# A change to a kernel

A Trainium2 kernel in raw Bass. Each change is traced through the code before it is run; then its result is given, and at the end why.

## The inputs

From the reference program:

~~~python
kernel_name = 'mk_seq_postln_d1_jaxref_r4_49c945'
_drawn_inputs = setup_inputs
def setup_inputs(seed: int=0):
    np.random.seed(seed)
    _w = jnp.asarray
    def _L0_attn_setup():
        import jax, jax.numpy as jnp
        import numpy as np
        DIM_MODEL = 512
        DQK = 64
        DV = 64
        NUM_HEADS = 32
        NUM_GROUPS = 8
        H_PER_G = NUM_HEADS // NUM_GROUPS
        ROPE_THETA = 10000.0
        RMS_EPS = 1e-06
        def _rope(x):
            d = x.shape[-1]
            s = x.shape[-2]
            inv_freq = 1.0 / ROPE_THETA ** (jnp.arange(0, d, 2, dtype=jnp.float32) / d)
            ang = jnp.arange(s, dtype=jnp.float32)[:, None] * inv_freq[None, :]
            cos, sin = (jnp.cos(ang), jnp.sin(ang))
            x1, x2 = (x[..., :d // 2], x[..., d // 2:])
            return jnp.concatenate([x1 * cos - x2 * sin, x2 * cos + x1 * sin], axis=-1)
        key = jax.random.key(seed)
        k1, k2, k3 = jax.random.split(key, 3)
        b, s = (2, 512)
        concat = NUM_HEADS * DQK + NUM_GROUPS * (DQK + DV)
        x = jax.random.normal(k1, (b, s, DIM_MODEL), dtype=jnp.float32)
        w_in = jax.random.normal(k2, (concat, DIM_MODEL), dtype=jnp.float32) * DIM_MODEL ** (-0.5)
        w_out = jax.random.normal(k3, (DIM_MODEL, NUM_HEADS * DV), dtype=jnp.float32) * (NUM_HEADS * DV) ** (-0.5)
        rms_w = jnp.ones((DIM_MODEL,), dtype=jnp.float32)
        return {'x': x, 'w_in': w_in, 'w_out': w_out, 'rms_w': rms_w}
    _L0_attn_in = _L0_attn_setup()
    def _L0_ffn_setup():
        import jax, jax.numpy as jnp
        import numpy as np
        def ternary_quantize(t, threshold, scale):
            return jnp.where(t > threshold, scale, jnp.where(t < -threshold, -scale, 0.0)).astype(t.dtype)
        key = jax.random.key(seed)
        k1, k2, k3 = jax.random.split(key, 3)
        B, S, D = (4, 1024, 512)
        x = jax.random.normal(k1, (B, S, D), dtype=jnp.float32)
        weight = jax.random.normal(k2, (D, D), dtype=jnp.float32) * 0.02
        rram_variation = jax.random.normal(k3, (D, D), dtype=jnp.float32) * 0.05
        return {'x': x, 'weight': weight, 'rram_variation': rram_variation}
    _L0_ffn_in = _L0_ffn_setup()
    _d = {'L0_attn_x': _L0_attn_in['x'], 'L0_attn_w_in': _L0_attn_in['w_in'], 'L0_attn_w_out': _L0_attn_in['w_out'], 'L0_attn_rms_w': _L0_attn_in['rms_w'], 'L0_ffn_weight': _L0_ffn_in['weight'], 'L0_ffn_rram_variation': _L0_ffn_in['rram_variation']}
    _x0 = _d['L0_attn_x']
    _d['L0_attn_x'] = jax.random.normal(jax.random.fold_in(jax.random.key(seed), 1), (2, 1024, 512), dtype=_x0.dtype)
    del _x0
    return _d
def setup_inputs(seed=0):
    import zlib
    import numpy as np
    out = dict(_drawn_inputs(seed))
    spreads = {'L0_attn_rms_w': (1.0, 0.2)}
    factors = {}
    for name, (base, spread) in spreads.items():
        noise = np.random.default_rng([zlib.crc32(name.encode()), seed]).standard_normal(out[name].shape)
        drawn = base * np.exp(spread * noise) if base else spread * noise
        out[name] = jnp.asarray(drawn.astype(out[name].dtype))
    for name, factor in factors.items():
        out[name] = (out[name] * factor).astype(out[name].dtype)
    return out
~~~

## The kernel

This version passes the check below. Parts that the changes do not touch are left out, as marked.

~~~python
from contextlib import ExitStack
import concourse.bass as bass
from concourse import mybir
F32 = mybir.dt.float32
F32R = mybir.dt.float32r
BF16 = mybir.dt.bfloat16
ALU = mybir.AluOpType
ACT = mybir.ActivationFunctionType
AX_X = mybir.AxisListType.X
P = 128
DH = 64
NG = 8
HG = 4
BANK = 512
MASKED = -1e30
ROPE_THETA = 10000.0
RMS_EPS = 1e-6
LN_EPS = 1e-5
TH_X, SC_X = 0.33, 0.5
TH_W, SC_W = 0.2, 0.6
NT = 8
HALF = NT // 2
CHUNKS = 12
UNITS = NT * (NT + 1) // 2
BODY = 2 * UNITS
KEYS = NT * P
P_SLOTS = 15
P_BASE = (0, 1, 3, 7, 0, 9, 0, 7)
PLACE = (1, 2, 0)
SCORED = (0, 4, 8, 12, 16, 24, 32, 40, 48)
P_AFTER = ((-1, 6), (-1, 6), (-1, 6), (-1, 7), (0, 2), (0, 3), (0, 4), (0, 5))
X_KINDS = ("pj", "vt", "op", "norm", "tern", "ffn")
RING = 2
STEPS = 8
FIRST_TILES = 8
POOL_TILES = 14
def first_unit(s):
    return s * (s + 1) // 2
def score_steps(s):
    if s < HALF:
        return [(h, 0) for h in range(HG)]
    return [(h, c) for pair in (0, 2) for c in range(2) for h in (pair, pair + 1)]
def k_slots(b, half):
    return 0 if half else HALF + HALF * (b % 2)
def swaps(n):
    return sum(32 if m % 3 == 0 else 64 for m in range(n, -1, -2))
class Plan:
    def __init__(self, slots, units):
        self.units = units
        self.ahead = [[] for _ in range(slots)]
        self.behind = [[] for _ in range(slots)]
    def number(self):
        self.x = {}
        for u in range(len(self.ahead)):
            for e in self.ahead[u] + self.behind[u]:
                if e[0] in X_KINDS:
                    self.x[e] = len(self.x)
        return self
FIRST = (
    ('xn', 0), ('sq', 0), ('xn', 1), ('xn', 2), ('norm', 0), ('w', 0), ('xn', 3), ('norm', 1), ('w', 1), ('w', 2),
    ('norm', 2), ('norm', 3), ('w', 3), ('xn', 4), ('xn', 5), ('sq', 1), ('pj', 2, 0, 2), ('sw', 2, 0, 2),
    ('ro', 2, 0, 2), ('consts',), ('pj', 2, 0, 0), ('norm', 4), ('hl', 2, 0, 2), ('sw', 2, 0, 0), ('pj', 2, 0, 1),
    ('vt', 2, 0), ('ro', 2, 0, 0), ('xn', 6), ('norm', 5), ('sw', 2, 0, 1), ('xn', 7), ('hl', 2, 0, 0),
    ('ro', 2, 0, 1), ('sc', 2, 0, 0, 0), ('sc', 2, 0, 1, 0), ('norm', 6), ('hl', 2, 0, 1), ('norm', 7),
    ('ex', 2, 0, 0), ('ex', 2, 0, 1), ('sc', 2, 0, 2, 0), ('sc', 2, 0, 3, 0), ('ex', 2, 0, 2), ('ex', 2, 0, 3),
    ('sc', 2, 1, 0, 0), ('sc', 2, 1, 1, 0), ('sc', 2, 1, 2, 0), ('sc', 2, 1, 3, 0), ('rc', 2, 0), ('rc', 2, 1),
    ('rs', 2, 0), ('ex', 2, 1, 0), ('rs', 2, 1), ('ex', 2, 1, 1), ('ex', 2, 1, 2), ('ex', 2, 1, 3)
)
OPENING = dict(
    SCORES=(
# ... lines 71 to 85 left out
    PROJECT=(
# ... lines 87 to 92 left out
    SQUARES=(0, 3),
    NORMS=(
        (20, 24), (26, 34), (36, 41), (42, 44), (49, 57), (65, 97), (107, 136), (151, 167)
    ),
    W_OUT=(10, 20),
    LOAD=213,
    W_IN=(296, 296, 300, 300),
    OUTPUT=(
# ... lines 101 to 104 left out
MIDDLE = dict(
    SCORES=(
# ... lines 107 to 121 left out
    PROJECT=(
# ... lines 123 to 127 left out
    W_OUT=(51, 51),
    LOAD=177,
    W_IN=(255, 260, 287, 294),
    OUTPUT=(
# ... lines 132 to 135 left out
FINAL = dict(
    SCORES=(
# ... lines 138 to 151 left out
    PROJECT=(
# ... lines 153 to 155 left out
    W_OUT=(29, 30),
    FFN_IN=(
        (254, 314), (322, 334), (344, 366), (374, 388)
    ),
    OUTPUT=(
# ... lines 161 to 164 left out
    LAYER=(
# ... lines 166 to 172 left out
def body_plan(opening, last):
    plan = Plan(BODY + (15 if last else 0), BODY)
    at_pass = OPENING if opening else FINAL if last else MIDDLE
    placed = []
    def put(at, e):
        placed.append((at, len(placed), e))
    for b, s in [(0, s) for s in range(2, NT)] + [(1, s) for s in range(NT)] + (
            [] if last else [(2, 0), (2, 1)]):
        scores, exps, norm, spread = at_pass["SCORES"][b * NT + s - 2]
        for at, (h, c) in zip(scores, score_steps(s)):
# ... lines 183 to 194 left out
        for n, at in enumerate(at_pass["SQUARES"]):
# ... lines 196 to 199 left out
    for c, at in enumerate(at_pass["W_OUT"]):
        put(at, ("wo", c))
    if not last:
        put(at_pass["LOAD"], ("lw",))
        for c, at in enumerate(at_pass["W_IN"]):
            put(at, ("w", c))
    else:
        for n, (loaded, turned) in enumerate(at_pass["FFN_IN"]):
            put(loaded, ("fl", n))
            put(turned, ("fw", n))
        for t in range(2 * NT):
            for kind, at in zip(("ln", "x1", "tn", "tern", "ffn", "res", "out"), at_pass["LAYER"][t]):
                put(at, (kind, t))
# ... lines 213 to 216 left out
        for kind, lag in zip(("oe", "on", "oh", "op"), at_pass["OUTPUT"][b * NT + s + 1]):
            put(STEPS * end + lag, (kind, b, s))
    for at, _, e in sorted(placed):
# ... lines 220 to 222 left out
def first_plan():
    plan = Plan(1, 0)
    plan.ahead[0] = list(FIRST)
    return plan.number()
def seq_block(nc, x, w_in, w_out, rms_w, ffn_w, ffn_r, cos, sin, ident_d, tri_d, row_d, out):
    B, S, D = x.shape
    TT = B * S // P
    KC = D // P
    QC = HG * DH
    WC = QC + 2 * DH
    NQ = NG * QC
    assert B == 2 and S == NT * P and D == BANK and WC <= BANK
    LAST = NG - 1
    first, opening = first_plan(), body_plan(True, False)
    middle, final = [body_plan(False, False) for _ in range(1, LAST)], body_plan(False, True)
    plans = [first, opening] + middle + [final]
    first.base, first.past = 0, None
    for past, plan in zip(plans, plans[1:]):
        plan.base, plan.past = past.base + len(past.x), past
    x_v = x.rearrange("b (t p) d -> p (b t) d", p=P)
    out_v = out.rearrange("b (t p) d -> p (b t) d", p=P)
    with ExitStack() as ctx:
        def sb(name, shape, dt=F32):
            return ctx.enter_context(nc.sbuf_tensor(name, shape, dt))
        def ps(name):
            return ctx.enter_context(nc.psum_tensor(name, [P, BANK], F32))
        def sem(name):
            return ctx.enter_context(nc.semaphore(name))
# ... lines 251 to 262 left out
        neg_half = sb("neg_half", [P, TT])
        raw = sb("raw", [P, 3, D])
        win_raw = raw[:, :, :].rearrange("p a d -> p (a d)").rearrange("p (k w) -> p k w", k=KC)
        wout_raw = raw[:, 0:2, :]
        win_hi = sb("win_hi", [P, KC, WC], F32R)
        win_lo = sb("win_lo", [P, KC, WC], F32R)
        wout_hi = sb("wout_hi", [P, 2, D], F32R)
        wout_lo = sb("wout_lo", [P, 2, D], F32R)
        flat = sb("flat", [P, 2, BANK])
        swapped = sb("swapped", [P, 2, BANK])
        q_t = sb("q_t", [P, HG, NT * P], F32R)
        k_t = sb("k_t", [P, 2, 12 * P], F32R)
        v_sb = sb("v_sb", [P, 2, NT, P], F32R)
        neg_max = sb("neg_max", [P, 4, HG])
        low_max = sb("low_max", [P, HG])
        total = sb("total", [P, 4, HG])
        prob = sb("prob", [P, P_SLOTS * BANK])
        prob_hi = sb("prob_hi", [P, 2, BANK], F32R)
        prob_lo = sb("prob_lo", [P, 2, BANK], F32R)
        o_low = sb("o_low", [DH, BANK])
        o_raw = sb("o_raw", [P, 2, P])
        recip = sb("recip", [P, 2, 32])
        turned = sb("turned", [P, 2, 32])
        spread = sb("spread", [P, 2, 2, P])
        o_hi = sb("o_hi", [P, 2, P], F32R)
# ... lines 288 to 292 left out
        s_ps = ctx.enter_context(nc.psum_tensor("s", [P, 2 * BANK], F32))
        t_ps = [ps("t0"), ps("t1")]
# ... lines 295 to 299 left out
        x_in = [sem(f"x_in{n}") for n in range(4)]
        x_tile_in = [sem(f"x_tile_in{n}") for n in range(4)]
        ffn_in = [sem(f"ffn_in{n}") for n in range(2)]
        win_in = sem("win_in")
        wout_in = sem("wout_in")
        consts_set = sem("consts_set")
        consts_cast = sem("consts_cast")
        ss_done = sem("ss_done")
        rstd_mid = sem("rstd_mid")
        rstd_done = sem("rstd_done")
        xn_done = sem("xn_done")
        y_hi_done = sem("y_hi_done")
        y_lo_done = sem("y_lo_done")
# ... lines 313 to 317 left out
        x_full = sem("x_full")
        win_hi_done = sem("win_hi_done")
        win_done = sem("win_done")
        wout_hi_done = sem("wout_hi_done")
        wout_done = sem("wout_done")
        flat_done = sem("flat_done")
        swapped_in = [sem(f"swapped_in{n}") for n in range(2)]
        products_done = sem("products_done")
        roped = sem("roped")
        parts_hi = sem("parts_hi")
        part_lo = sem("part_lo")
        parts_done = sem("parts_done")
        table_in = [sem(f"table_in{n}") for n in range(2)]
        v_hi_done = sem("v_hi_done")
        v_done = sem("v_done")
        sc_full = sem("sc_full")
        max_done = sem("max_done")
        ex_done = sem("ex_done")
        t_done = sem("t_done")
        recip_done = sem("recip_done")
        rows_done = sem("rows_done")
        row_in = [sem(f"row_in{n}") for n in range(2)]
        spread_in = [sem(f"spread_in{n}") for n in range(2)]
        prob_hi_done = sem("prob_hi_done")
        prob_lo_done = sem("prob_lo_done")
# ... lines 343 to 362 left out
        def wait(eng, s, g, per_pass, count):
            count += g * per_pass
            if count > met_counts.get((eng, s), 0):
                met_counts[eng, s] = count
                eng.wait_ge(s, count)
        def x_bank(plan, e):
            return x_ps[(plan.base + plan.x[e]) % RING]
        def wait_x_full(eng, plan, g, e):
            wait(eng, x_full, 0, 0, plan.base + plan.x[e] + 1)
            return x_bank(plan, e)
        def wait_x_free(eng, plan, g, e):
# ... lines 374 to 379 left out
            if kind == "pj":
                b, half, c = what
                wait(eng, flat_done, g, CHUNKS, chunk(b - back, half, c) + 1)
            elif kind == "vt":
                wait(eng, v_done, g, 4, 2 * (what[0] - back) + what[1] + 1)
            elif kind == "op":
                wait(eng, acc_done, g, 2 * NT, (what[0] - back) * NT + what[1] + 1)
            elif kind == "norm":
                eng.wait_ge(y_lo_done, what[0] + 1)
            elif kind == "tern":
                eng.wait_ge(xq_done, what[0] + 1)
            elif kind == "ffn":
                eng.wait_ge(x2_done, what[0] + 1)
        def chunk(b, half, c):
            return 3 * (2 * b + half) + PLACE[c]
        def scored(b, s, h=0, c=0):
            return b * SCORED[NT] + SCORED[s] + score_steps(s).index((h, c))
        STEPS_MADE = 2 * SCORED[NT]
        def unit_of(u):
            b, u = divmod(u, UNITS)
            s = max(s for s in range(NT) if first_unit(s) <= u)
            return b, s, u - first_unit(s)
        def over_bodies(eng, one):
            for g, plan in enumerate(plans, -1):
                one(g, plan)
        def scratch(n):
            return prob[:, n * BANK:(n + 1) * BANK]
        def tern_tile(t):
            return raw[:, t % 3, :]
        def xn_tile(t):
            return scratch(9 + t % 3) if t < FIRST_TILES else raw[:, 2, :]
        def prob_row(s, h):
            start, cols = P_BASE[s] * BANK, (s + 1) * P
            return prob[:, start + h * cols:start + (h + 1) * cols]
        def below(eng, t):
            if t < 3:
                eng.wait_ge(ffn_lo_done, KC)
            else:
                eng.wait_ge(xq_done, t - 2)
            eng.tensor_scalar(tern_tile(t), acc[:, t, :], -TH_X, None, ALU.is_lt).then_inc(below_done, 1)
        def xq_tile(t):
            return yt_hi[:, :, D + (t % 2) * P:D + (t % 2 + 1) * P]
        def q_half(half):
            return slice(half * BANK, (half + 1) * BANK)
        def k_half(b, half):
            return slice(k_slots(b, half) * P, (k_slots(b, half) + HALF) * P)
        @block.sync
        def _(sp):
            def load_x(n):
                sp.dma_start(acc[:, 4 * n:4 * n + 4, :], x_v[:, 4 * n:4 * n + 4, :]).then_inc(x_in[n], 16)
            def load_win(g):
                sp.dma_start(win_raw[:, :, :], w_in[g]).then_inc(win_in, 16)
            def load_wout(g):
                sp.dma_start(wout_raw[:, :, :], w_out[g]).then_inc(wout_in, 16)
# ... lines 434 to 445 left out
            def store(t):
                sp.wait_ge(out_done, t + 1)
                sp.dma_start(out_v[:, t, :], acc[:, t, :]).then_inc(stored, 16)
            def one(g, plan):
                for u in range(len(plan.ahead)):
                    for e in plan.ahead[u] + plan.behind[u]:
# ... lines 452 to 486 left out
                        elif e[0] == "fl":
                            n = e[1]
                            sp.wait_ge(wout_done, 2 * NG)
                            if n:
                                sp.wait_ge(ffn_w_done, n)
                            sp.dma_start(raw[:, 0, :], ffn_w[n * P:(n + 1) * P, :]).then_inc(ffn_in[0], 16)
                            sp.dma_start(raw[:, 1, :], ffn_r[n * P:(n + 1) * P, :]).then_inc(ffn_in[1], 16)
            over_bodies(sp, one)
            sp.wait_ge(stored, 16 * TT)
        @block.gpsimd
        def _(pool):
            pool.memset(recip[:, :, :], 0.0).then_inc(consts_set, 1)
            pool.memset(neg_half[:, :], -0.5).then_inc(consts_set, 1)
            pool.memset(mask[:, 0:KEYS - P], 0.0).then_inc(consts_set, 1)
            def inverse_std(n, t):
                inv = inv_std[:, n, t % 4:t % 4 + 1]
                pool.wait_ge(var_done[n], t + 1)
                if t >= 4:
                    pool.wait_ge((x1_done, out_done)[n], t - 3)
                pool.tensor_scalar(inv, moments[:, n, t % 4, 1:2], 1.0, LN_EPS, ALU.mult, ALU.add
                                   ).then_inc(inv_step[n], 1)
                pool.wait_ge(inv_step[n], t + 1)
                pool.tensor_tensor(inv, inv, neg_half[:, 0:1], ALU.pow).then_inc(inv_done[n], 1)
                pool.wait_ge(inv_done[n], t * 2 + 1)
                pool.tensor_scalar(shift[:, n, t % 4:t % 4 + 1], moments[:, n, t % 4, 0:1], inv, -1.0,
                                   ALU.mult, ALU.mult).then_inc(inv_done[n], 1)
            def pool_idle(g, e):
                kind, *what = e
                if kind == "ro":
                    wait(pool, roped, g, CHUNKS, chunk(*what) + 1)
                elif kind == "on":
                    wait(pool, o_t_done, g, 2 * NT, what[0] * NT + what[1] + 1)
                elif kind == "oh":
                    wait(pool, o_lo_done, g, 2 * NT, what[0] * NT + what[1] + 1)
                elif kind == "sq":
                    pool.wait_ge(rstd_done, what[0] + 1)
                elif kind == "fl":
# ... lines 524 to 527 left out
                    n = ("ln", "res").index(kind)
                    pool.wait_ge(inv_done[n], (what[0] + 1) * 2)
            def one(g, plan):
                before = None
                for u in range(len(plan.ahead)):
                    for e in plan.ahead[u] + plan.behind[u]:
                        if (e[0] not in ("ln", "res", "sq", "ro", "hl", "on", "oh", "fl", "x1")
                                or plan is first and e[0] in ("ro", "hl")):
                            continue
                        if e[0] == "fl":
                            n = e[1]
                            pool.wait_ge(ffn_in[0], 16 * (n + 1))
                            pool.wait_ge(ffn_in[1], 16 * (n + 1))
# ... lines 541 to 549 left out
                            pool.wait_ge(tern_step, 3 * n + 3)
                            pool.tensor_tensor(raw[:, 2, :], raw[:, 2, :], raw[:, 1, :], ALU.add).then_inc(ffn_w_done, 1)
                        elif e[0] == "x1":
                            t = e[1]
                            if t < POOL_TILES:
                                pool.wait_ge(x1_done, t + 1)
                                below(pool, t)
                        elif e[0] in ("ln", "res"):
                            inverse_std(("ln", "res").index(e[0]), e[1])
                        elif e[0] == "sq":
                            n = e[1]
                            some = slice(4 * n, 4 * n + 4)
                            pool.wait_ge(ss_done, 4 * n + 4)
                            pool.tensor_scalar(rstd[:, some], ss[:, some], 1.0 / D, RMS_EPS, ALU.mult, ALU.add
                                               ).then_inc(rstd_mid, 1)
                            pool.wait_ge(rstd_mid, n + 1)
# ... lines 566 to 617 left out
        def _(act):
            def move_ternary(t, bank):
                if t >= 2:
                    act.wait_ge(x2_done, t - 1)
                act.activation(xq_tile(t), bank[:, :].rearrange("p (k q) -> p k q", k=KC), ACT.Copy
                               ).then_inc(xq_done, 1)
            def normalise(n, t):
                act.wait_ge(inv_done[n], t * 2 + 2)
                act.activation(acc[:, t, :], acc[:, t, :], ACT.Identity, bias=shift[:, n, t % 4:t % 4 + 1],
                               scale=inv_std[:, n, t % 4:t % 4 + 1]).then_inc((x1_done, out_done)[n], 1)
            def one(g, plan):
                for u in range(len(plan.ahead)):
                    if u < plan.units:
                        wait(act, t_done, g, BODY, u + 1)
                        wait(act, pv_done, g, BODY, u - 1)
                        act.activation(prob_hi[:, u % 2, :], t_ps[u % 2][:, :], ACT.Copy).then_inc(prob_hi_done, 1)
                    for e in plan.ahead[u] + plan.behind[u]:
                        if e[0] == "tern":
                            move_ternary(e[1], wait_x_full(act, plan, g, e))
                        elif e[0] == "x1":
                            normalise(0, e[1])
                        elif e[0] == "out":
# ... lines 640 to 664 left out
                        elif e[0] == "w":
                            wait(act, win_in, g, 16, 32)
                            if plan is first:
                                act.wait_ge(rms_in, 16)
                            act.activation(win_hi[:, e[1], :], win_raw[:, e[1], :], ACT.Copy, scale=rms[:, e[1]:e[1] + 1]
                                           ).then_inc(win_hi_done, 1)
                        elif e[0] == "wo":
                            wait(act, wout_in, g, 16, 16)
                            if plan is not opening:
                                wait_x_full(act, plan, g, ("op", -1, NT - 1))
                            act.activation(wout_hi[:, e[1], :], wout_raw[:, e[1], :], ACT.Copy).then_inc(wout_hi_done, 1)
                        elif e[0] == "fw":
                            act.wait_ge(ffn_w_done, e[1] + 1)
                            act.activation(ffn_hi[:, e[1], :], raw[:, 2, :], ACT.Copy).then_inc(ffn_hi_done, 1)
                        elif e[0] == "pj":
                            _, b, half, c = e
                            n = chunk(b, half, c)
                            bank = wait_x_full(act, plan, g, e)
                            wait(act, parts_done, g, CHUNKS, n - 1)
                            if n % 3 == 2:
                                wait(act, v_hi_done, g, 4, 2 * b + half + 1)
                            act.activation(flat[:, n % 2, :], bank[:, :], ACT.Copy).then_inc(flat_done, 1)
                        elif e[0] == "hl":
                            _, b, half, c = e
                            n = chunk(b, half, c)
                            x, at = flat[:, n % 2, :], q_half(half)
                            wait(act, roped, g, CHUNKS, n + 1)
                            if c < 2:
                                wait(act, sc_full, g, STEPS_MADE, (b - 1) * SCORED[NT] + SCORED[HALF * (half + 1)])
                                act.activation(q_t[0:DH, 2 * c, at], x[0:DH, :], ACT.Copy)
                                act.activation(q_t[DH:P, 2 * c + 1, at], x[DH:P, :], ACT.Copy).then_inc(parts_hi, 1)
                            else:
                                wait(act, sc_full, g, STEPS_MADE, (b if half else b - 1) * SCORED[NT])
                                for rows in (slice(0, DH), slice(DH, P)):
                                    mm = act.activation(k_t[rows, 0, k_half(b, half)], x[0:DH, :], ACT.Copy)
# ... lines 700 to 714 left out
        def _(dve):
            def statistics(n, t):
                dve.bn_stats(stats[:, n, t % 4, :], acc[:, t, :]).then_inc(stat_done[n], 1)
            def moments_of(n, t):
                dve.wait_ge(stat_done[n], t + 1)
                if t >= 4:
                    dve.wait_ge(inv_done[n], (t - 3) * 2)
                dve.bn_aggr(moments[:, n, t % 4, :], stats[:, n, t % 4, :]).then_inc(var_done[n], 1)
            def ternary(t):
                if t >= POOL_TILES:
                    dve.wait_ge(x1_done, t + 1)
                    below(dve, t)
                dve.wait_ge(below_done, t + 1)
                dve.scalar_tensor_tensor(out=tern_tile(t), in0=acc[:, t, :], scalar=TH_X, in1=tern_tile(t),
                                         op0=ALU.is_gt, op1=ALU.subtract).then_inc(tern_done, 1)
            def residual(t, bank):
                dve.scalar_tensor_tensor(out=acc[:, t, :], in0=bank[:, :], scalar=SC_X, in1=acc[:, t, :],
                                         op0=ALU.mult, op1=ALU.add).then_inc(x2_done, 1)
            def one(g, plan):
                def events(some):
                    for e in some:
# ... lines 736 to 822 left out
                        elif e[0] == "w":
                            k = e[1]
                            wait(dve, win_hi_done, g, 4, 4 + k + 1)
                            dve.scalar_tensor_tensor(out=win_lo[:, k, :], in0=win_raw[:, k, :], scalar=rms[:, k:k + 1],
                                                     in1=win_hi[:, k, :].bitcast(F32), op0=ALU.mult, op1=ALU.subtract
                                                     ).then_inc(win_done, 1)
                        elif e[0] == "wo":
                            k = e[1]
                            wait(dve, wout_hi_done, g, 2, k + 1)
                            dve.tensor_tensor(wout_lo[:, k, :], wout_raw[:, k, :], wout_hi[:, k, :].bitcast(F32),
                                              ALU.subtract).then_inc(wout_done, 1)
                        elif e[0] == "fw":
                            n = e[1]
                            dve.wait_ge(ffn_hi_done, n + 1)
                            dve.tensor_tensor(ffn_lo[:, n, :], raw[:, 2, :], ffn_hi[:, n, :].bitcast(F32), ALU.subtract
                                              ).then_inc(ffn_lo_done, 1)
                        elif e[0] == "vt":
                            _, b, half = e
                            hh, some = 2 * b + half, slice(HALF * half, HALF * (half + 1))
                            v = wait_x_full(dve, plan, g, e)[:, :].rearrange("p (t d) -> p t d", t=HALF)[:, :, DH:P]
                            wait(dve, pv_done, g, BODY, (b - 1) * UNITS)
                            dve.tensor_copy(v_sb[:, b % 2, some, 0:DH], v).then_inc(v_hi_done, 1)
                            wait(dve, v_hi_done, g, 4, hh + 1)
                            dve.tensor_tensor(v_sb[:, b % 2, some, DH:P], v, v_sb[:, b % 2, some, 0:DH].bitcast(F32),
                                              ALU.subtract).then_inc(v_done, 1)
                        elif e[0] == "oe":
                            _, b, s = e
                            kk = b * NT + s
                            wait(dve, o_low_done, g, 2 * NT, kk + 1)
                            wait(dve, o_lo_done, g, 2 * NT, kk)
                            top = ot_ps[kk % 2][0:DH, :].rearrange("p (c a q) -> p a c q", c=2, a=2)
                            low = o_low[:, :].rearrange("p (c a q) -> p a c q", c=2, a=2)
                            dve.tensor_tensor(o_raw[0:DH, :, :], top[:, 0], low[:, 0], ALU.add)
                            dve.tensor_tensor(o_raw[DH:P, :, :], top[:, 1], low[:, 1], ALU.add).then_inc(o_raw_done, 1)
                        elif e[0] == "op":
                            _, b, s = e
# ... lines 859 to 861 left out
                            if plan is opening:
                                dve.scalar_tensor_tensor(out=tile, in0=tile, scalar=2.0, in1=bank[:, :], op0=ALU.mult,
                                                         op1=ALU.add).then_inc(acc_done, 1)
                            else:
                                dve.tensor_tensor(tile, tile, bank[:, :], ALU.add).then_inc(acc_done, 1)
                for u in range(len(plan.ahead)):
                    events(plan.ahead[u])
                    if u < plan.units:
                        wait(dve, prob_hi_done, g, BODY, u + 1)
                        wait(dve, pv_done, g, BODY, u - 1)
                        dve.tensor_tensor(prob_lo[:, u % 2, :], t_ps[u % 2][:, :], prob_hi[:, u % 2, :].bitcast(F32),
                                          ALU.subtract).then_inc(prob_lo_done, 1)
                    events(plan.behind[u])
            over_bodies(dve, one)
        @block.tensor
        def _(pe):
            pe.wait_ge(ident_in, 16)
            def turn_ternary(t, bank):
                pe.wait_ge(tern_done, t + 1)
                for c in range(KC):
                    mm = pe.transpose(bank[:, c * P:(c + 1) * P], tern_tile(t)[:, c * P:(c + 1) * P], ident[:, :])
                return mm
            def feed_forward(t, bank):
                pe.wait_ge(xq_done, t + 1)
                for c in range(KC):
                    for w in (ffn_hi, ffn_lo):
                        mm = pe.matmul(bank[:, :], xq_tile(t)[:, c, :], w[:, c, :], start=(c == 0 and w is ffn_hi),
                                       stop=(c == KC - 1 and w is ffn_lo))
                return mm
            def one(g, plan):
                def values(u):
                    b, s, j = unit_of(u)
                    k = b * NT + s
                    wait(pe, prob_hi_done, g, BODY, u + 1)
                    if j == 0:
                        wait(pe, o_raw_done, g, 2 * NT, k - 1)
                    values_t = v_sb[:, b % 2, j, :]
                    pe.matmul(ot_ps[k % 2][:, :], values_t, prob_hi[:, u % 2, :], start=(j == 0), stop=False)
                    wait(pe, prob_lo_done, g, BODY, u + 1)
                    pe.matmul(ot_ps[k % 2][:, :], values_t, prob_lo[:, u % 2, :], start=False, stop=(j == s)
                              ).then_inc(pv_done, 1)
                def events(some):
                    for e in some:
                        if e[0] in X_KINDS:
                            wait_x_free(pe, plan, g, e)
                            bank = x_bank(plan, e)
                        if e[0] == "tern":
                            turn_ternary(e[1], bank).then_inc(x_full, 1)
                        elif e[0] == "ffn":
                            if e[1] == 0:
                                pe.wait_ge(ffn_lo_done, KC)
                            feed_forward(e[1], bank).then_inc(x_full, 1)
                        elif e[0] == "norm":
                            t = e[1]
                            pe.wait_ge(xn_done, t + 1)
                            for k in range(KC):
                                mm = pe.transpose(bank[:, k * P:(k + 1) * P], xn_tile(t)[:, k * P:(k + 1) * P],
                                                  ident[:, :])
                            mm.then_inc(x_full, 1)
                        elif e[0] == "sc":
                            _, b, s, h, c = e
                            n = scored(b, s, h, c)
                            cols, off = min(BANK, (s + 1) * P - c * BANK), n % 2 * BANK
                            keys = k_slots(b, c) * P
                            wait(pe, parts_done, g, CHUNKS, chunk(b, s // HALF, h // 2) + 1)
                            wait(pe, max_done, g, STEPS_MADE, n - 1)
                            for part in range(2):
                                mm = pe.matmul(s_ps[:, off:off + cols], q_t[:, h, s * P:(s + 1) * P],
                                               k_t[:, part, keys:keys + cols], start=(part == 0), stop=(part == 1))
                            mm.then_inc(sc_full, 1)
                        elif e[0] == "pj":
                            _, b, half, c = e
                            wait(pe, win_done, g, 4, 8 if b == 2 else 4)
                            start = (b % 2) * NT + half * HALF
                            if plan is first or plan is opening and b < 2:
                                pe.wait_ge(y_lo_done, start + HALF)
                            at, some = slice(start * P, (start + HALF) * P), slice(c * P, (c + 1) * P)
                            for k in range(KC):
                                for n, (w, y) in enumerate(((win_hi, yt_hi), (win_hi, yt_lo), (win_lo, yt_hi))):
                                    mm = pe.matmul(bank[:, :], w[:, k, some], y[:, k, at],
                                                   start=(k == 0 and n == 0), stop=(k == KC - 1 and n == 2))
                            mm.then_inc(x_full, 1)
                        elif e[0] == "vt":
                            _, b, half = e
                            n = chunk(b, half, 2)
                            wait(pe, roped, g, CHUNKS, n + 1)
                            for i in range(HALF):
                                mm = pe.transpose(bank[:, i * P:(i + 1) * P], flat[:, n % 2, i * P:(i + 1) * P],
                                                  ident[:, :])
                            mm.then_inc(x_full, 1)
                        elif e[0] == "op":
                            _, b, s = e
                            wait(pe, wout_done, g, 2, 2 if b >= 0 else 0)
                            wait(pe, o_hi_done, g, 2 * NT, b * NT + s + 1)
                            wait(pe, o_lo_done, g, 2 * NT, b * NT + s + 1)
                            for c in range(2):
                                for n, (o, w) in enumerate(((o_hi, wout_hi), (o_hi, wout_lo), (o_lo, wout_hi))):
                                    mm = pe.matmul(bank[:, :], o[:, c, :], w[:, c, :], start=(c == 0 and n == 0),
                                                   stop=(c == 1 and n == 2))
                            mm.then_inc(x_full, 1)
# ... lines 962 to 979 left out
_INS = ["L0_attn_x", "L0_attn_w_in", "L0_attn_w_out", "L0_attn_rms_w", "L0_ffn_weight", "L0_ffn_rram_variation"]
def shape_constants(seq):
# ... lines 982 to 988 left out
    return {
        "cos_dram": np.ascontiguousarray(np.tile(cos.T, (4, 1))),
        "sin_dram": np.ascontiguousarray(np.tile(np.concatenate([-sin.T, sin.T], 0), (2, 1))),
        "ident_dram": np.eye(P, dtype=f), "tri_dram": later,
    }
def weight_layout(w_in, w_out):
    import numpy as np
    width = w_in.shape[1]
    k_from, v_from = NG * HG * DH, NG * (HG + 1) * DH
    q, k, v = (some.reshape(NG, -1, width) for some in (w_in[:k_from], w_in[k_from:v_from], w_in[v_from:]))
    rows = np.concatenate([q, k, v], 1)
    return {
        "L0_attn_w_in": np.ascontiguousarray(rows.reshape(NG, rows.shape[1], -1, P).transpose(0, 3, 2, 1)),
        "L0_attn_w_out": np.ascontiguousarray(w_out.T.reshape(NG, -1, P, w_out.shape[0]).transpose(0, 2, 1, 3)),
    }
def kernel(**inputs):
# ... lines 1005 to 1015 left out
    args = [nc.dram_tensor(n, a.shape, mybir.dt.from_np(a.dtype), kind="ExternalInput").ap() for n, a in arrays.items()]
    args.append(nc.dram_tensor("recip_rows", [2, HG, P], F32).ap())
    args.append(nc.dram_tensor("out", shape, F32, kind="ExternalOutput").ap())
# ... lines 1019 to 1021 left out
~~~

## The check

Each version is built for the chip and then run in the instruction-level simulator with its race detector on. The run must end, and the outputs must be finite and agree with the reference within bounds. A version can fail by a data race, a semaphore race, a deadlock, NaN or inf, wrong values, a read of memory that it has not written, or a refusal by the build. The simulator fills memory that was never written with NaN and refuses most reads of bytes that still belong to an earlier tile.

## Change 1, to the kernel above

~~~diff
--- before.py
+++ after.py
@@ -4,6 +4,7 @@
 F32 = mybir.dt.float32
 F32R = mybir.dt.float32r
 BF16 = mybir.dt.bfloat16
+F16 = mybir.dt.float16
 ALU = mybir.AluOpType
 ACT = mybir.ActivationFunctionType
 AX_X = mybir.AxisListType.X
@@ -18,6 +19,9 @@
 LN_EPS = 1e-5
 TH_X, SC_X = 0.33, 0.5
 TH_W, SC_W = 0.2, 0.6
+P_SCALE = 2.0 ** 14
+V_SCALE = 2.0 ** 11
+TINY = 1e-35
 NT = 8
 HALF = NT // 2
 CHUNKS = 12
@@ -29,7 +33,7 @@
 PLACE = (1, 2, 0)
 SCORED = (0, 4, 8, 12, 16, 24, 32, 40, 48)
 P_AFTER = ((-1, 6), (-1, 6), (-1, 6), (-1, 7), (0, 2), (0, 3), (0, 4), (0, 5))
-X_KINDS = ("pj", "vt", "op", "norm", "tern", "ffn")
+X_KINDS = ("pj", "vt", "op", "norm", "tern", "ffn", "nv")
 RING = 2
 STEPS = 8
 FIRST_TILES = 8
@@ -58,7 +62,7 @@
         return self
 FIRST = (
     ('xn', 0), ('sq', 0), ('xn', 1), ('xn', 2), ('norm', 0), ('w', 0), ('xn', 3), ('norm', 1), ('w', 1), ('w', 2),
-    ('norm', 2), ('norm', 3), ('w', 3), ('xn', 4), ('xn', 5), ('sq', 1), ('pj', 2, 0, 2), ('sw', 2, 0, 2),
+    ('norm', 2), ('norm', 3), ('w', 3), ('nv',), ('xn', 4), ('xn', 5), ('sq', 1), ('pj', 2, 0, 2), ('sw', 2, 0, 2),
     ('ro', 2, 0, 2), ('consts',), ('pj', 2, 0, 0), ('norm', 4), ('hl', 2, 0, 2), ('sw', 2, 0, 0), ('pj', 2, 0, 1),
     ('vt', 2, 0), ('ro', 2, 0, 0), ('xn', 6), ('norm', 5), ('sw', 2, 0, 1), ('xn', 7), ('hl', 2, 0, 0),
     ('ro', 2, 0, 1), ('sc', 2, 0, 0, 0), ('sc', 2, 0, 1, 0), ('norm', 6), ('hl', 2, 0, 1), ('norm', 7),
@@ -203,6 +207,7 @@
         put(at_pass["LOAD"], ("lw",))
         for c, at in enumerate(at_pass["W_IN"]):
             put(at, ("w", c))
+        put(at_pass["W_IN"][-1] + 10, ("nv",))
     else:
         for n, (loaded, turned) in enumerate(at_pass["FFN_IN"]):
             put(loaded, ("fl", n))
@@ -272,13 +277,19 @@
         swapped = sb("swapped", [P, 2, BANK])
         q_t = sb("q_t", [P, HG, NT * P], F32R)
         k_t = sb("k_t", [P, 2, 12 * P], F32R)
-        v_sb = sb("v_sb", [P, 2, NT, P], F32R)
+        v_sb = sb("v_sb", [P, 2, NT, P], F16)
         neg_max = sb("neg_max", [P, 4, HG])
         low_max = sb("low_max", [P, HG])
         total = sb("total", [P, 4, HG])
         prob = sb("prob", [P, P_SLOTS * BANK])
-        prob_hi = sb("prob_hi", [P, 2, BANK], F32R)
-        prob_lo = sb("prob_lo", [P, 2, BANK], F32R)
+        prob_hi = sb("prob_hi", [P, 2, BANK], F16)
+        prob_lo = sb("prob_lo", [P, 2, BANK], F16)
+        squares = sb("squares", [P, KC, P], F32R)
+        ones = sb("ones", [P, 2], F32R)
+        v_norm = sb("v_norm", [P, 2])
+        v_scale = sb("v_scale", [P, 2])
+        v_twice = sb("v_twice", [P, 2])
+        v_back = sb("v_back", [P, 2])
         o_low = sb("o_low", [DH, BANK])
         o_raw = sb("o_raw", [P, 2, P])
         recip = sb("recip", [P, 2, 32])
@@ -303,6 +314,7 @@
         win_in = sem("win_in")
         wout_in = sem("wout_in")
         consts_set = sem("consts_set")
+        ones_set = sem("ones_set")
         consts_cast = sem("consts_cast")
         ss_done = sem("ss_done")
         rstd_mid = sem("rstd_mid")
@@ -329,6 +341,11 @@
         parts_done = sem("parts_done")
         table_in = [sem(f"table_in{n}") for n in range(2)]
         v_hi_done = sem("v_hi_done")
+        squares_done = sem("squares_done")
+        v_norm_done = sem("v_norm_done")
+        v_scale_done = sem("v_scale_done")
+        v_twice_done = sem("v_twice_done")
+        v_back_done = sem("v_back_done")
         v_done = sem("v_done")
         sc_full = sem("sc_full")
         max_done = sem("max_done")
@@ -384,6 +401,8 @@
                 wait(eng, v_done, g, 4, 2 * (what[0] - back) + what[1] + 1)
             elif kind == "op":
                 wait(eng, acc_done, g, 2 * NT, (what[0] - back) * NT + what[1] + 1)
+            elif kind == "nv":
+                wait(eng, v_norm_done, g, 1, 2 if past is plan else 1)
             elif kind == "norm":
                 eng.wait_ge(y_lo_done, what[0] + 1)
             elif kind == "tern":
@@ -495,6 +514,8 @@
             sp.wait_ge(stored, 16 * TT)
         @block.gpsimd
         def _(pool):
+            pool.memset(ones[:, :].bitcast(F32), 1.0).then_inc(ones_set, 1)
+            pool.memset(v_norm[:, :], 1.0).then_inc(ones_set, 1)
             pool.memset(recip[:, :, :], 0.0).then_inc(consts_set, 1)
             pool.memset(neg_half[:, :], -0.5).then_inc(consts_set, 1)
             pool.memset(mask[:, 0:KEYS - P], 0.0).then_inc(consts_set, 1)
@@ -514,6 +535,8 @@
                 kind, *what = e
                 if kind == "ro":
                     wait(pool, roped, g, CHUNKS, chunk(*what) + 1)
+                elif kind == "nv":
+                    wait(pool, v_scale_done, g, 1, 2)
                 elif kind == "on":
                     wait(pool, o_t_done, g, 2 * NT, what[0] * NT + what[1] + 1)
                 elif kind == "oh":
@@ -531,7 +554,7 @@
                 before = None
                 for u in range(len(plan.ahead)):
                     for e in plan.ahead[u] + plan.behind[u]:
-                        if (e[0] not in ("ln", "res", "sq", "ro", "hl", "on", "oh", "fl", "x1")
+                        if (e[0] not in ("ln", "res", "sq", "ro", "hl", "on", "oh", "fl", "x1", "nv")
                                 or plan is first and e[0] in ("ro", "hl")):
                             continue
                         if e[0] == "fl":
@@ -556,6 +579,14 @@
                                 below(pool, t)
                         elif e[0] in ("ln", "res"):
                             inverse_std(("ln", "res").index(e[0]), e[1])
+                        elif e[0] == "nv":
+                            n = (g + 1) % 2
+                            if plan is first:
+                                pool.wait_ge(ones_set, 2)
+                                pool.wait_ge(consts_set, 3)
+                            wait(pool, v_norm_done, g, 1, 2)
+                            pool.tensor_tensor(v_scale[:, n:n + 1], v_norm[:, n:n + 1], neg_half[:, 0:1], ALU.pow
+                                               ).then_inc(v_scale_done, 1)
                         elif e[0] == "sq":
                             n = e[1]
                             some = slice(4 * n, 4 * n + 4)
@@ -630,7 +661,8 @@
                     if u < plan.units:
                         wait(act, t_done, g, BODY, u + 1)
                         wait(act, pv_done, g, BODY, u - 1)
-                        act.activation(prob_hi[:, u % 2, :], t_ps[u % 2][:, :], ACT.Copy).then_inc(prob_hi_done, 1)
+                        act.activation(prob_hi[:, u % 2, :], t_ps[u % 2][:, :], ACT.Copy, scale=P_SCALE
+                                       ).then_inc(prob_hi_done, 1)
                     for e in plan.ahead[u] + plan.behind[u]:
                         if e[0] == "tern":
                             move_ternary(e[1], wait_x_full(act, plan, g, e))
@@ -668,11 +700,17 @@
                                 act.wait_ge(rms_in, 16)
                             act.activation(win_hi[:, e[1], :], win_raw[:, e[1], :], ACT.Copy, scale=rms[:, e[1]:e[1] + 1]
                                            ).then_inc(win_hi_done, 1)
+                        elif e[0] == "nv":
+                            wait(act, win_hi_done, g, 4, 8)
+                            act.activation(squares[:, :, :], win_hi[:, :, QC:WC].bitcast(F32), ACT.Square
+                                           ).then_inc(squares_done, 1)
                         elif e[0] == "wo":
                             wait(act, wout_in, g, 16, 16)
+                            wait(act, v_back_done, g, 1, 1)
                             if plan is not opening:
                                 wait_x_full(act, plan, g, ("op", -1, NT - 1))
-                            act.activation(wout_hi[:, e[1], :], wout_raw[:, e[1], :], ACT.Copy).then_inc(wout_hi_done, 1)
+                            act.activation(wout_hi[:, e[1], :], wout_raw[:, e[1], :], ACT.Copy,
+                                           scale=v_back[:, g % 2:g % 2 + 1]).then_inc(wout_hi_done, 1)
                         elif e[0] == "fw":
                             act.wait_ge(ffn_w_done, e[1] + 1)
                             act.activation(ffn_hi[:, e[1], :], raw[:, 2, :], ACT.Copy).then_inc(ffn_hi_done, 1)
@@ -683,7 +721,13 @@
                             wait(act, parts_done, g, CHUNKS, n - 1)
                             if n % 3 == 2:
                                 wait(act, v_hi_done, g, 4, 2 * b + half + 1)
-                            act.activation(flat[:, n % 2, :], bank[:, :], ACT.Copy).then_inc(flat_done, 1)
+                            if c < 2:
+                                act.activation(flat[:, n % 2, :], bank[:, :], ACT.Copy).then_inc(flat_done, 1)
+                            else:
+                                group = (g + b // 2) % 2
+                                wait(act, v_scale_done, g, 1, 1 + b // 2)
+                                act.activation(flat[:, n % 2, :], bank[:, :], ACT.Copy,
+                                               scale=v_scale[:, group:group + 1]).then_inc(flat_done, 1)
                         elif e[0] == "hl":
                             _, b, half, c = e
                             n = chunk(b, half, c)
@@ -829,8 +873,23 @@
                         elif e[0] == "wo":
                             k = e[1]
                             wait(dve, wout_hi_done, g, 2, k + 1)
-                            dve.tensor_tensor(wout_lo[:, k, :], wout_raw[:, k, :], wout_hi[:, k, :].bitcast(F32),
-                                              ALU.subtract).then_inc(wout_done, 1)
+                            dve.scalar_tensor_tensor(out=wout_lo[:, k, :], in0=wout_raw[:, k, :],
+                                                     scalar=v_back[:, g % 2:g % 2 + 1],
+                                                     in1=wout_hi[:, k, :].bitcast(F32), op0=ALU.mult, op1=ALU.subtract
+                                                     ).then_inc(wout_done, 1)
+                        elif e[0] == "nv":
+                            n = (g + 1) % 2
+                            bank = wait_x_full(dve, plan, g, e)
+                            if plan is first:
+                                dve.wait_ge(ones_set, 2)
+                            dve.tensor_scalar(v_norm[DH:P, n:n + 1], bank[DH:P, 0:1], V_SCALE ** -2, TINY, ALU.mult, ALU.add
+                                              ).then_inc(v_norm_done, 1)
+                            wait(dve, v_scale_done, g, 1, 2)
+                            for rows in (slice(0, DH), slice(DH, P)):
+                                mm = dve.tensor_scalar(v_twice[rows, n:n + 1], v_scale[DH:P, n:n + 1], P_SCALE, None, ALU.mult)
+                            mm.then_inc(v_twice_done, 1)
+                            wait(dve, v_twice_done, g, 1, 2)
+                            dve.reciprocal(v_back[:, n:n + 1], v_twice[:, n:n + 1]).then_inc(v_back_done, 1)
                         elif e[0] == "fw":
                             n = e[1]
                             dve.wait_ge(ffn_hi_done, n + 1)
@@ -843,7 +902,7 @@
                             wait(dve, pv_done, g, BODY, (b - 1) * UNITS)
                             dve.tensor_copy(v_sb[:, b % 2, some, 0:DH], v).then_inc(v_hi_done, 1)
                             wait(dve, v_hi_done, g, 4, hh + 1)
-                            dve.tensor_tensor(v_sb[:, b % 2, some, DH:P], v, v_sb[:, b % 2, some, 0:DH].bitcast(F32),
+                            dve.tensor_tensor(v_sb[:, b % 2, some, DH:P], v, v_sb[:, b % 2, some, 0:DH],
                                               ALU.subtract).then_inc(v_done, 1)
                         elif e[0] == "oe":
                             _, b, s = e
@@ -869,8 +928,9 @@
                     if u < plan.units:
                         wait(dve, prob_hi_done, g, BODY, u + 1)
                         wait(dve, pv_done, g, BODY, u - 1)
-                        dve.tensor_tensor(prob_lo[:, u % 2, :], t_ps[u % 2][:, :], prob_hi[:, u % 2, :].bitcast(F32),
-                                          ALU.subtract).then_inc(prob_lo_done, 1)
+                        dve.scalar_tensor_tensor(out=prob_lo[:, u % 2, :], in0=t_ps[u % 2][:, :], scalar=P_SCALE,
+                                                 in1=prob_hi[:, u % 2, :], op0=ALU.mult, op1=ALU.subtract
+                                                 ).then_inc(prob_lo_done, 1)
                     events(plan.behind[u])
             over_bodies(dve, one)
         @block.tensor
@@ -940,6 +1000,14 @@
                                 for n, (w, y) in enumerate(((win_hi, yt_hi), (win_hi, yt_lo), (win_lo, yt_hi))):
                                     mm = pe.matmul(bank[:, :], w[:, k, some], y[:, k, at],
                                                    start=(k == 0 and n == 0), stop=(k == KC - 1 and n == 2))
+                            mm.then_inc(x_full, 1)
+                        elif e[0] == "nv":
+                            if plan is first:
+                                pe.wait_ge(ones_set, 2)
+                            wait(pe, squares_done, g, 1, 2)
+                            for k in range(KC):
+                                mm = pe.matmul(bank[:, 0:2], squares[:, k, :], ones[:, :], start=(k == 0),
+                                               stop=(k == KC - 1))
                             mm.then_inc(x_full, 1)
                         elif e[0] == "vt":
                             _, b, half = e
~~~

### Trace

1. The diff in order.
 - Constants: `F16`, `P_SCALE` 2^14, `V_SCALE` 2^11, `TINY`. `"nv"` joins `X_KINDS`.
 - `FIRST` gains `('nv',)` after `('w', 3)`. Non-final bodies get it at `W_IN[-1] + 10`.
 - `v_sb`, `prob_hi`, `prob_lo` become fp16. New tensors are `squares`, `ones`, `v_norm`, `v_scale`, `v_twice`, `v_back`, with six semaphores.
 - `wait_x_free` and `pool_idle` gain an `nv` case.
 - Pool: memsets of `ones` and `v_norm`, and the `nv` power.
 - Act: scaled `prob_hi`, `squares`, `wout_hi` scaled by `v_back`, `flat` of c==2 scaled by `v_scale`.
 - DVE: scaled `wout_lo`, the `nv` chain, fp16 `v_sb` low part, scaled `prob_lo`.
 - PE: an `nv` matmul into an x bank.

2. Semaphore counts. The plans are first (g=-1), opening (0), six middles (1..6) and final (7). `nv` occurs in g=-1..6, eight times. PE's `wait(pe, squares_done, g, 1, 2)` is 1 at g=-1, 5 at g=3, 8 at g=6, which is the number of increments including that plan's own. `v_norm_done`, `v_scale_done` and `v_twice_done` follow the same formula. `wait(act, v_back_done, g, 1, 1)` is 1 in opening and 8 in final, both existing. Each semaphore has one incrementing engine.

3. Which column? `nv` writes `n = (g + 1) % 2`: 0 at g=-1, for group 0. `wo` at g=0 reads `v_back[:, 0:1]`. `pj` with b=2 at g=-1 has group (-1+1)%2 = 0 and waits for 1; with b<2 at g=0 it has group 0 and waits for 1. At g=3, b<2 uses column 1, written at g=2 with n=1; b=2 uses column 0, written at g=3. The indices agree.

4. Can the first plan lock? Act's `nv` waits `win_hi_done` 8-4=4, met by w 0..3. PE has x events norm 0..3, then nv as number 4 in bank 0, whose previous user norm 2 comes earlier. DVE waits x_full, increments `v_norm_done`, then waits for Pool. Pool waits `ones_set` 2 and `consts_set` 3, matching its printed memsets, then `v_norm_done` 1. No link points to a later event. The next user of bank 0, `('pj', 2, 0, 0)`, has number 6 and waits on `v_norm_done`; its formula `2 if past is plan else 1` gives g+2 for this plan and g+1 for the preceding one. The surrounding lines of `wait_x_free` are left out.

5. Do later plans lock? Act's b=2 `pj` needs this plan's `v_scale_done`, so `nv` must precede it. That `pj` already needs `win_done` 8, hence lies after the last `w`; whether it lies after +10 depends on `PROJECT`, left out. The printed lines show no inversion.

6. Overwrites of the two-column tensors. At g, Pool rewrites `v_scale` column (g+1)%2, last read by Act's b<2 `pj` in g-1. Pool waits `v_norm_done`, which follows x_full, which follows `squares_done`, incremented by Act after those reads; Act is a strict FIFO. `v_back` is last read by `wo` at g-1 on Act (same chain) and on DVE (an earlier instruction of the writer, covered by DVE's own waits on `v_scale_done` and `v_twice_done` before the reciprocal). `v_norm` was read by Pool for an `nv` whose `v_scale_done` DVE waited on. `squares` is rewritten by Act after its b=2 `pj` waited for the previous `v_scale_done`, downstream of PE's x_full. All ordered.

7. `v_twice` is written by two instructions and only the second increments. Is the reciprocal stale on the first half? DVE is a strict FIFO and the wait covers completion of the second, so the first is complete. The write at rows 0:DH reads rows DH:P in and lands at partition 0, a partition move of 64 lanes at legal starts.

8. First writers. `v_norm` rows 0:DH are 1.0 from Pool; DVE writes only DH:P, after `ones_set` 2. `v_scale` is then full, `v_twice` is written in both halves, `v_back` in all rows. `ones` is complete before PE reads it. Nothing is unwritten.

9. What is computed? `win_hi[:, :, QC:WC]` is [128,4,128], K columns then V columns. The matmul gives for output row m the sum of squares of column m; rows 64..127 are V. `v_scale` = 2048/norm there and 1 for K, so K in `flat` keeps its value. With y of RMS 1 and D=512, |v| is at most norm·22.63, scaled about 46,341, below fp16's 65,504. The scaled probabilities reach 16,384 if `prob` is at most 1, as an exponential less its maximum gives. The exponent lines are left out.

10. Undoing the scale. Output rows of `ot_ps` are 0:64 high and 64:128 low, both scaled by `v_scale[64+d]`·2^14. `oe` places head pairs at rows d and 64+d. `v_twice` holds `v_scale[64+d]`·2^14 at both, so `v_back` is the right inverse per row of `w_out`, whose layout is (head in pair, d). Act's `wout_hi` and DVE's `wout_lo` use the same factor. Precision: high plus low fp16 give about 22 bits, with subnormals reached only at very small scaled values. Values stay close to the former ones.

11. Rope on chunk 2 could touch scaled V rows. Those lines are left out; V was unchanged by rope before, and a per-row scale on V rows commutes with leaving them alone. K rows have scale 1.

12. Operand rules. `prob_lo` takes one PSUM input and one fp16 SBUF input; `v_sb` likewise. PE gets fp16 on both sides. The DVE read of `bank[DH:P, 0:1]` is one PSUM input. The Pool power has only SBUF operands. In `nv`, DVE reads its bank after x_full, and PE's next use of it waits for `v_norm_done`, so no bank collision arises.

13. `pool.memset(ones[:, :].bitcast(F32), 1.0)` feeds a float32r matmul although written as float32. Does the build demand a float32r-typed producer? 1.0 is exact in either form, so values are safe; the Trainium skill does not say whether a build check exists. No refusal can be drawn from a printed line. N=2 fits one bank.

14. Space: `v_sb` shrinks 4096 B per partition, `prob_hi` and `prob_lo` 2048 each, 8192 in all; `squares` adds 2048 and the rest a few dozen. Net smaller.

15. Weighing. No fault follows from the printed lines. The riskiest new access is the rewrite of `v_scale` against Act's reads, closed by `wait(pool, v_norm_done, g, 1, 2)`. Residual risks are the build's view of `ones` and the unseen position of b=2 `pj` relative to `nv`. The forecast is that the version will pass.

Verdict before the run: it passes the check (chance of passing: 74 in 100).

### Result

The version passed the check. It also gave the right result on a Trainium2 chip.

## Why change 1 passed

A near version failed with a data race:

~~~text
RaceCondition: Serialization hazard (Pool instruction with Q7 core 0 reading SBUF partitions 64-79 then Pool instruction with Q7 core 4 reading SBUF partitions 64-79): the earlier instruction is Pool instruction #13 and engine Pool is only synchronized with Pool instructions through #12 when the current instruction issues; two Q7 cores both reading, or both writing, the same 16 SBUF partitions at the same time can corrupt data and hang the Pool engine (seen on trn2 hardware). Make the Pool engine wait for the earlier instruction's completion before it issues the current one.
Earlier instruction:
[cut]
~~~

From that version to this one:

~~~diff
--- before.py
+++ after.py
@@ -289,4 +289,5 @@
         v_norm = sb("v_norm", [P, 2])
         v_scale = sb("v_scale", [P, 2])
+        v_twice = sb("v_twice", [P, 2])
         v_back = sb("v_back", [P, 2])
         o_low = sb("o_low", [DH, BANK])
@@ -515,5 +516,5 @@
         def _(pool):
             pool.memset(ones[:, :].bitcast(F32), 1.0).then_inc(ones_set, 1)
-            pool.memset(v_scale[:, :], 1.0).then_inc(ones_set, 1)
+            pool.memset(v_norm[:, :], 1.0).then_inc(ones_set, 1)
             pool.memset(recip[:, :, :], 0.0).then_inc(consts_set, 1)
             pool.memset(neg_half[:, :], -0.5).then_inc(consts_set, 1)
@@ -585,5 +586,5 @@
                                 pool.wait_ge(consts_set, 3)
                             wait(pool, v_norm_done, g, 1, 2)
-                            pool.tensor_tensor(v_scale[DH:P, n:n + 1], v_norm[DH:P, n:n + 1], neg_half[DH:P, 0:1], ALU.pow
+                            pool.tensor_tensor(v_scale[:, n:n + 1], v_norm[:, n:n + 1], neg_half[:, 0:1], ALU.pow
                                                ).then_inc(v_scale_done, 1)
                         elif e[0] == "sq":
@@ -880,12 +881,14 @@
                             n = (g + 1) % 2
                             bank = wait_x_full(dve, plan, g, e)
+                            if plan is first:
+                                dve.wait_ge(ones_set, 2)
                             dve.tensor_scalar(v_norm[DH:P, n:n + 1], bank[DH:P, 0:1], V_SCALE ** -2, TINY, ALU.mult, ALU.add
                                               ).then_inc(v_norm_done, 1)
                             wait(dve, v_scale_done, g, 1, 2)
                             for rows in (slice(0, DH), slice(DH, P)):
-                                mm = dve.tensor_scalar(v_norm[rows, n:n + 1], v_scale[DH:P, n:n + 1], P_SCALE, None, ALU.mult)
+                                mm = dve.tensor_scalar(v_twice[rows, n:n + 1], v_scale[DH:P, n:n + 1], P_SCALE, None, ALU.mult)
                             mm.then_inc(v_twice_done, 1)
                             wait(dve, v_twice_done, g, 1, 2)
-                            dve.reciprocal(v_back[:, n:n + 1], v_norm[:, n:n + 1]).then_inc(v_back_done, 1)
+                            dve.reciprocal(v_back[:, n:n + 1], v_twice[:, n:n + 1]).then_inc(v_back_done, 1)
                         elif e[0] == "fw":
                             n = e[1]
~~~

The easiest place to break was Pool's new power instruction. It now reads and writes full columns: `pool.tensor_tensor(v_scale[:, n:n + 1], v_norm[:, n:n + 1], neg_half[:, 0:1], ALU.pow`. Every operand starts at partition 0, so core 4 serves partitions 64-79, as in Pool's other printed full-height instructions.

The near version started the operands at `DH`, that is 64. Q7 cores are counted from the start partition, so core 0 read partitions 64-79. The message pairs that read with a later Pool instruction whose core 4 reads the same partitions, with no completion wait between them. Instruction #13 is likely the first `nv` power; the message as printed does not name the pair. The rule that decides the case comes from the message.

Reading all rows needs valid rows 0:DH. `pool.memset(v_norm[:, :], 1.0)` supplies them, and 1.0 to the power -0.5 leaves K's scale at 1. DVE first waits `dve.wait_ge(ones_set, 2)`, then writes only `v_norm[DH:P, n:n + 1]`. The scale times `P_SCALE` goes to `v_twice`, so rows 0:DH of `v_norm` stay 1.0 when the column is reused two groups later. Full-height reads with the old write into `v_norm` would spoil K's scale then (not run).

The trace in hindsight. The forecast was right, but the trace did not examine the risk that the near version exposes. Step 12 closed the Pool power with "has only SBUF operands" and did not ask which Q7 core serves which partitions. Step 8 came nearest: it found `v_norm` rows 0:DH at 1.0, with DVE writing only DH:P after `ones_set` 2. Step 9 used the resulting K scale of 1.

The result settles step 13's doubt about building `ones` through a bitcast, and shows that step 5's unseen order of `nv` and the b=2 `pj` does not lock. Steps 4, 5, 9 and 11 rested partly on left-out lines.

To carry over. When a change adds a Pool instruction on a partition slice, compare the start partitions of its operands with those of neighbouring Pool instructions touching the same partitions, and look for a completion wait. If the slice is widened instead, check that the extra rows hold valid values on every reuse.
